# A change to a kernel

A Trainium2 kernel in raw Bass for eight cores. Each change is traced through the code before it is run; then its result is given, and at the end why.

## The inputs

The reference program's inputs, by name, type and shape, before any split over the cores:

~~~text
dense_ctx: float32 [1024, 16]
ids: int32 [1024, 32]
tbl_0: float32 [12500, 64]
tbl_1: float32 [125000, 64]
tbl_2: float32 [1250, 64]
tbl_3: float32 [125000, 64]
tbl_4: float32 [125000, 64]
tbl_5: float32 [1000, 64]
tbl_6: float32 [1250, 64]
tbl_7: float32 [1000, 64]
tbl_8: float32 [1250, 64]
tbl_9: float32 [1250, 64]
tbl_10: float32 [12500, 64]
tbl_11: float32 [1000, 64]
tbl_12: float32 [1000, 64]
tbl_13: float32 [1000, 64]
tbl_14: float32 [12500, 64]
tbl_15: float32 [1250, 64]
tbl_16: float32 [12500, 64]
tbl_17: float32 [1250, 64]
tbl_18: float32 [1250, 64]
tbl_19: float32 [1250, 64]
tbl_20: float32 [1250, 64]
tbl_21: float32 [12500, 64]
tbl_22: float32 [12500, 64]
tbl_23: float32 [1000, 64]
tbl_24: float32 [1000, 64]
tbl_25: float32 [12500, 64]
tbl_26: float32 [1000, 64]
tbl_27: float32 [1000, 64]
tbl_28: float32 [1000, 64]
tbl_29: float32 [1250, 64]
tbl_30: float32 [1250, 64]
tbl_31: float32 [1000, 64]
W_top1: float32 [208, 512]
b_top1: float32 [512]
W_top2: float32 [512, 256]
b_top2: float32 [256]
W_top3: float32 [256, 1]
L0_rec_w0: float32 [128, 1024]
L0_rec_b0: float32 [128]
L0_rec_w1: float32 [128, 2048]
L0_rec_b1: float32 [128]
~~~

## The kernel

This version passes the check below.

~~~python
from contextlib import ExitStack
import numpy as np
import concourse.bass as bass
from concourse import mybir
F32 = mybir.dt.float32
F32R = mybir.dt.float32r
I32 = mybir.dt.int32
ALU = mybir.AluOpType
ACT = mybir.ActivationFunctionType
AXIS = mybir.AxisListType
CORES = 8
P = 128
FIELDS = 32
DIM = 64
HID = 64
DIRECT = 64
OUT = HID + DIRECT
N = 512
SPT = N // DIM
HALF = FIELDS // 2
GATHERS = FIELDS * SPT // P
X_ROWS = 2 * FIELDS
GROUPS = P // FIELDS
RIGHTS = FIELDS // GROUPS
UNIT = RIGHTS // 2
LEFTS = HID // FIELDS
PLAIN = (0, 0)
SPLIT = ((0, UNIT), (1, 0), (1, UNIT))
NSPLIT = len(SPLIT)
FIRST = 1
OTHERS = slice(0, NSPLIT, 2)
LEFT0_STEP = 4
X_SLOTS = 3
OTHER_SLOTS = 2
STACK_SLOTS = 2
PAIR_TILES = 2
ALONE = 2 * PAIR_TILES
ALONE_EARLY = 2
SETS = ((2, 3, 4), (5, 6, 7))
SET_AT = (2, 8)
PAIR_ROWS = HALF * PAIR_TILES
STACK = 3 * PAIR_ROWS
EARLY_GATHERS = 12
EARLY_WRITES = 8
KIND_ALONE = UNIT
KIND_STACK = UNIT + 1
FIRST_KINDS = UNIT + 1
KINDS = FIRST_KINDS + PAIR_TILES
def build(nc, ids, table, w0_pairs, w0_stacks, w1_blocks, W_top1, W_top2, columns, dense, out):
    S = dense.shape[1]
    DENSE = dense.shape[0]
    TILES = S // SPT
    H1, H2 = W_top1.shape[1], W_top2.shape[1]
    M1, M2 = H1 // P, H2 // P
    LOW = DIRECT + DENSE
    assert FIELDS * 2 == HID == DIM and HALF * SPT == P and TILES % PAIR_TILES == 0
    assert M1 == 2 * LEFTS and M2 == 2 and LOW <= P and TILES > EARLY_GATHERS > EARLY_WRITES
    x_dram = nc.dram_tensor("x_rows", (TILES, X_ROWS, N), F32, kind="Internal").ap()
    with ExitStack() as ctx:
        def sb(name, shape, dt=F32):
            return ctx.enter_context(nc.sbuf_tensor(name, shape, dt))
        def ps(name, shape):
            return ctx.enter_context(nc.psum_tensor(name, shape, F32))
        def sem(name):
            return ctx.enter_context(nc.semaphore(name))
        id_base = sb("id_base", [P, GATHERS * TILES + GATHERS], I32)
        table_rows = sb("table_rows", [P, GATHERS * TILES], I32)
        rows = sb("rows", [P, TILES, GATHERS, DIM])
        xrot = sb("xrot", [P, X_SLOTS, RIGHTS, N])
        xoth = sb("xoth", [P, OTHER_SLOTS, N])
        xlow = sb("xlow", [P, N])
        xhigh = sb("xhigh", [P, N])
        z0 = sb("z0", [P, UNIT, N])
        za = sb("za", [P, 2, N])
        zq = sb("zq", [P, N])
        zqh = sb("zqh", [P, N], F32R)
        zql = sb("zql", [P, N], F32R)
        zps = sb("zps", [P, STACK_SLOTS, N], F32R)
        zp = sb("zp", [P, UNIT, N])
        z = sb("z", [P, NSPLIT, UNIT, N])
        zh = sb("zh", [P, NSPLIT, UNIT, N], F32R)
        zl = sb("zl", [P, NSPLIT, UNIT, N], F32R)
        sum_low = sb("sum_low", [P, S])
        sum_high = sb("sum_high", [P, S])
        w0 = sb("w0", [P, KINDS, OUT])
        wp = sb("wp", [P, PAIR_TILES, OUT], F32R)
        w1p = sb("w1p", [P, UNIT, OUT])
        w1h = sb("w1h", [P, NSPLIT, UNIT, OUT], F32R)
        w1l = sb("w1l", [P, NSPLIT, UNIT, OUT], F32R)
        cols = sb("cols", [P, columns.shape[1]])
        hA = sb("hA", [P, M1, S])
        hB = sb("hB", [P, M2, S])
        yrow = sb("yrow", [1, S])
        flat = z[:, :, :, :].rearrange("p i j n -> p i (j n)")
        w0_ab = flat[:, 1, 0:2 * FIRST_KINDS * OUT].rearrange("p (e k o) -> p e k o", e=2, k=FIRST_KINDS)
        w1s = flat[:, 2, 0:NSPLIT * UNIT * OUT].rearrange("p (i j o) -> p i j o", i=NSPLIT, j=UNIT)
        w0_st = hA[:, :, :].rearrange("p m s -> p (m s)").rearrange("p (e k o) -> p e k o", e=2, k=PAIR_TILES)
        flat_rows = rows[:, :, :, :].rearrange("p t g d -> p (t g d)")
        wA = flat_rows[:, 0:2 * H1].rearrange("p (k n) -> p k n", k=2)
        wB = flat_rows[:, 2 * H1:2 * H1 + M1 * H2].rearrange("p (m n) -> p m n", m=M1)
        bias0 = cols[:, 0:1]
        bias1 = cols[:, 1:2]
        biasA = cols[:, 2:2 + M1]
        biasB = cols[:, 2 + M1:2 + M1 + M2]
        wC = cols[:, 2 + M1 + M2:2 + M1 + 2 * M2]
        y0 = ps("y0", [P, N])
        other = ps("other", [P, N])
        y1 = ps("y1", [P, 2, N])
        topA = ps("topA", [P, 2 * LEFTS, N])
        left = topA[:, 0:LEFTS, :]
        ids_in = sem("ids_in")
        rows_known = sem("rows_known")
        gathered = [sem(f"gathered{t}") for t in range(TILES)]
        x_written = [sem(f"x_written{t}") for t in range(TILES)]
        w0_in = sem("w0_in")
        cols_in = sem("cols_in")
        w1_in = [sem(f"w1_in{i}") for i in range(2)]
        w1p_in = sem("w1p_in")
        top_in = sem("top_in")
        w0_stack_in = sem("w0_stack_in")
        w0_folded = sem("w0_folded")
        stack_folded = sem("stack_folded")
        wp_high = sem("wp_high")
        wp_low = sem("wp_low")
        w1_high = sem("w1_high")
        w1_low = sem("w1_low")
        x_start_in = [sem(f"x_start_in{h}") for h in range(2)]
        x_first_in = [sem(f"x_first_in{s}") for s in range(X_SLOTS)]
        x_second_in = [sem(f"x_second_in{s}") for s in range(X_SLOTS)]
        other_in = [sem(f"other_in{s}") for s in range(OTHER_SLOTS)]
        other_ready = sem("other_ready")
        alone_in = [sem(f"alone_in{t}") for t in range(ALONE)]
        alone_made = sem("alone_made")
        alone_late_made = sem("alone_late_made")
        set_in = sem("set_in")
        set_made = sem("set_made")
        set_high = sem("set_high")
        set_low = sem("set_low")
        stack_in = [sem(f"stack_in{s}") for s in range(STACK_SLOTS)]
        left_ready = [sem(f"left_ready{i}") for i in range(LEFTS)]
        z0_made = sem("z0_made")
        plain_made = sem("plain_made")
        z_made = [sem(f"z_made{i}") for i in range(NSPLIT)]
        z_high = [sem(f"z_high{i}") for i in range(NSPLIT)]
        z_low = [sem(f"z_low{i}") for i in range(NSPLIT)]
        l0_done = sem("l0_done")
        plain_done = sem("plain_done")
        high_done = [sem(f"high_done{i}") for i in range(NSPLIT)]
        low_done = [sem(f"low_done{i}") for i in range(NSPLIT)]
        direct_relu = sem("direct_relu")
        direct_summed = sem("direct_summed")
        last_relu = sem("last_relu")
        last_summed = sem("last_summed")
        hA_mm = sem("hA_mm")
        hA_ready = [sem(f"hA_ready{e}") for e in range(2)]
        hB_mm = sem("hB_mm")
        hB_ready = sem("hB_ready")
        y_mm = sem("y_mm")
        y_ready = sem("y_ready")
        y_out = sem("y_out")
        X_LOADS = GROUPS * 16
        OTHER_LOADS = GROUPS * 16
        STACK_LOADS = 3 * 16
        LEFT_PARTS = (2, 4)
        LOWER, UPPER = range(GROUPS // 2), range(GROUPS // 2, GROUPS)
        LAST = TILES - 1
        block = ctx.enter_context(nc.Block())
        def at_least(eng, s, value):
            if value > 0:
                eng.wait_ge(s, value)
        def view(ap, offset, dims):
            return bass.AP(ap.tensor, ap.offset + offset, [list(ap.ap[0])] + [list(d) for d in dims])
        def x_rows(t, row, dims):
            return bass.AP(x_dram.tensor, x_dram.offset + (t * X_ROWS + row) * N, [list(d) for d in dims])
        def set_pairs_before(k):
            return sum(len(s) for s in SETS[:k])
        def first_loads(t):
            return (t // X_SLOTS + (1 if t % X_SLOTS else 0)) * X_LOADS
        def second_loads(t):
            return (t // X_SLOTS + 1) * X_LOADS
        def load_x(eng, t, halves, groups=range(GROUPS)):
            s = t % X_SLOTS
            for h in halves:
                for g in groups:
                    src = x_rows(t, RIGHTS * g + UNIT * h, [[N, FIELDS], [1, UNIT * N]])
                    eng.dma_start(
                        xrot[FIELDS * g:FIELDS * (g + 1), s, UNIT * h:UNIT * (h + 1), :].rearrange("p j n -> p (j n)"),
                        src).then_inc((x_second_in if h else x_first_in)[s], 16)
        def load_start(eng, h, groups):
            n = UNIT // 2
            for g in groups:
                src = x_rows(0, RIGHTS * g + n * h, [[N, FIELDS], [1, n * N]])
                eng.dma_start(xrot[FIELDS * g:FIELDS * (g + 1), 0, n * h:n * (h + 1), :].rearrange("p j n -> p (j n)"),
                              src).then_inc(x_start_in[h], 16)
        def load_alone(eng, t):
            g = FIELDS * t
            for part, row in ((xlow, 0), (xhigh, HALF)):
                eng.dma_start(part[g:g + FIELDS, :],
                              x_rows(t, row, [[N, FIELDS], [1, N]])).then_inc(alone_in[t], 16)
        def write_x(eng, t, copy):
            dst = x_rows(t, copy * FIELDS, [[DIM, P], [HALF * N, GATHERS], [1, DIM]])
            eng.dma_start(dst, rows[:, t, :, :]).then_inc(x_written[t], 16)
        def load_other(eng, t, groups=range(GROUPS)):
            for g in groups:
                eng.dma_start(xoth[FIELDS * g:FIELDS * (g + 1), t % OTHER_SLOTS, :],
                              x_rows(t, LEFT0_STEP * g, [[N, FIELDS], [1, N]])).then_inc(other_in[t % OTHER_SLOTS], 16)
        @block.gpsimd
        def _(pool):
            pool.wait_ge(ids_in, 16)
            nc.gpsimd.tensor_tensor(
                table_rows[:].rearrange("p (t g) -> p t g", g=GATHERS),
                id_base[:, 0:GATHERS * TILES].rearrange("p (t g) -> p t g", g=GATHERS),
                view(id_base[:], GATHERS * TILES, [[0, TILES], [1, GATHERS]]),
                ALU.add).then_inc(rows_known, 1)
            pool.wait_ge(rows_known, 1)
            def gather(t, g):
                n = GATHERS * t + g
                pool.indirect_dma_start(
                    out=rows[:, t, g, :], out_offset=None, in_=table,
                    in_offset=bass.IndirectOffsetOnAxis(ap=table_rows[:, n:n + 1], axis=0),
                ).then_inc(gathered[t], 16)
            def low1(i, t):
                pool.wait_ge(z_high[i], t + 1)
                at_least(pool, low_done[i], t)
                nc.gpsimd.tensor_tensor(zl[:, i, :, :], z[:, i, :, :], zh[:, i, :, :].bitcast(F32),
                                        ALU.subtract).then_inc(z_low[i], 1)
            def products_alone_late():
                for t in range(ALONE):
                    pool.wait_ge(alone_in[t], 32)
                nc.gpsimd.tensor_tensor(za[:, 1, :], xlow[:], xhigh[:], ALU.mult).then_inc(alone_late_made, 1)
            def products_set(k):
                pool.wait_ge(set_in, 32 * set_pairs_before(k + 1))
                if k:
                    pool.wait_ge(set_high, k)
                    pool.wait_ge(set_low, k)
                mine = slice(0, PAIR_ROWS * len(SETS[k]))
                nc.gpsimd.tensor_tensor(zq[mine, :], xlow[mine, :], xhigh[mine, :], ALU.mult).then_inc(set_made, 1)
            def low_set(k):
                pool.wait_ge(set_high, k + 1)
                if k:
                    for s in range(STACK_SLOTS):
                        used = [n for n in range(SETS[0][0], SETS[k][0]) if n % STACK_SLOTS == s]
                        pool.wait_ge(stack_in[s], len(used) * STACK_LOADS)
                mine = slice(0, PAIR_ROWS * len(SETS[k]))
                nc.gpsimd.tensor_tensor(zql[mine, :], zq[mine, :], zqh[mine, :].bitcast(F32),
                                        ALU.subtract).then_inc(set_low, 1)
            for t in range(EARLY_GATHERS):
                for g in range(GATHERS):
                    gather(t, g)
            pool.wait_ge(alone_made, ALONE_EARLY)
            low1(FIRST, 0)
            gather(EARLY_GATHERS, 0)
            low1(0, 0)
            gather(EARLY_GATHERS, 1)
            products_alone_late()
            low1(2, 0)
            for t in range(1, TILES):
                if t in SET_AT:
                    products_set(SET_AT.index(t))
                low1(0, t)
                if t + EARLY_GATHERS < TILES:
                    gather(t + EARLY_GATHERS, 0)
                if t in SET_AT:
                    low_set(SET_AT.index(t))
                if t < LAST:
                    low1(1, t)
                if t + EARLY_GATHERS < TILES:
                    gather(t + EARLY_GATHERS, 1)
                if t < LAST:
                    low1(2, t)
        @block.sync
        def _(sp):
            sp.dma_start(id_base[:], ids).then_inc(ids_in, 16)
            def load_set(k):
                for m, n in enumerate(SETS[k]):
                    g = PAIR_ROWS * m
                    both = [[N, HALF], [X_ROWS * N, PAIR_TILES], [1, N]]
                    sp.dma_start(xlow[g:g + PAIR_ROWS, :], x_rows(PAIR_TILES * n, 0, both)).then_inc(set_in, 16)
                    sp.dma_start(xhigh[g:g + PAIR_ROWS, :], x_rows(PAIR_TILES * n, HALF, both)).then_inc(set_in, 16)
            def stack_pair(n):
                k = next(k for k, s in enumerate(SETS) if n in s)
                g = PAIR_ROWS * SETS[k].index(n)
                s = n % STACK_SLOTS
                sp.wait_ge(set_high, k + 1)
                sp.wait_ge(set_low, k + 1)
                if n > SETS[0][0] + 1:
                    sp.wait_ge(l0_done, PAIR_TILES * (n - 1))
                for part, source in enumerate((zqh, zqh, zql)):
                    sp.dma_start(zps[PAIR_ROWS * part:PAIR_ROWS * (part + 1), s, :].bitcast(F32),
                                 source[g:g + PAIR_ROWS, :].bitcast(F32)).then_inc(stack_in[s], 16)
            sp.wait_ge(gathered[0], 16 * GATHERS)
            write_x(sp, 0, 0)
            sp.wait_ge(x_written[0], 32)
            load_other(sp, 0, LOWER)
            load_start(sp, 0, LOWER)
            sp.wait_ge(gathered[1], 16 * GATHERS)
            for copy in range(2):
                write_x(sp, 1, copy)
            load_start(sp, 1, LOWER)
            load_alone(sp, 0)
            sp.wait_ge(x_written[1], 32)
            load_other(sp, 1, LOWER)
            load_x(sp, 1, [0], LOWER)
            load_alone(sp, 1)
            load_x(sp, 0, [1], LOWER)
            for t in range(2, 4):
                sp.wait_ge(gathered[t], 16 * GATHERS)
                for copy in range(2):
                    write_x(sp, t, copy)
            load_x(sp, 1, [1])
            sp.wait_ge(x_written[2], 32)
            sp.wait_ge(other_ready, 1)
            load_other(sp, 2)
            load_alone(sp, 2)
            sp.wait_ge(x_written[3], 32)
            load_alone(sp, 3)
            load_x(sp, 2, range(2))
            for t in range(4, EARLY_WRITES):
                sp.wait_ge(gathered[t], 16 * GATHERS)
                for copy in range(2):
                    write_x(sp, t, copy)
            for t in range(TILES):
                if t + EARLY_WRITES < TILES:
                    sp.wait_ge(gathered[t + EARLY_WRITES], 16 * GATHERS)
                    for copy in range(2):
                        write_x(sp, t + EARLY_WRITES, copy)
                if t + 1 in SET_AT:
                    k = SET_AT.index(t + 1)
                    for m in SETS[k]:
                        for u in range(PAIR_TILES * m, PAIR_TILES * (m + 1)):
                            sp.wait_ge(x_written[u], 32)
                    if k:
                        sp.wait_ge(set_made, k)
                    else:
                        sp.wait_ge(alone_made, ALONE_EARLY)
                        sp.wait_ge(alone_late_made, 1)
                    load_set(k)
                n = t // PAIR_TILES + 1
                if t % PAIR_TILES == 0 and ALONE <= PAIR_TILES * n < TILES:
                    stack_pair(n)
                if t + X_SLOTS < TILES:
                    u = t + X_SLOTS
                    sp.wait_ge(x_written[u], 32)
                    sp.wait_ge(other_ready, u - OTHER_SLOTS + 1)
                    load_other(sp, u)
                    sp.wait_ge(plain_made, 2 * (t + 1))
                    sp.wait_ge(z_made[1], t + 1)
                    load_x(sp, u, [0])
                    sp.wait_ge(z_made[0], t + 1)
                    sp.wait_ge(z_made[2], t + 1)
                    load_x(sp, u, [1])
                if t == TILES - X_SLOTS:
                    for u in range(TILES):
                        sp.wait_ge(x_written[u], 32)
                    sp.dma_start(sum_low[DIRECT:LOW, :], dense).then_inc(top_in, 16)
                    sp.dma_start(wA[0:LOW, 0, :], W_top1[0:LOW, :]).then_inc(top_in, 16)
                    sp.dma_start(wA[:, 1, :], W_top1[LOW:LOW + OUT, :]).then_inc(top_in, 16)
                    sp.dma_start(wB, W_top2.rearrange("(m p) n -> p m n", p=P)).then_inc(top_in, 16)
            sp.wait_ge(y_ready, 1)
            sp.dma_start(out.rearrange("b a -> a b"), yrow[0:1, :]).then_inc(y_out, 16)
            sp.wait_ge(y_out, 16)
        @block.scalar
        def _(act):
            def place_other(t):
                act.wait_ge(other_in[t % OTHER_SLOTS], (t // OTHER_SLOTS + 1) * OTHER_LOADS)
                at_least(act, z0_made, 2 * t)
                nc.scalar.activation(other[:], xoth[:, t % OTHER_SLOTS, :], ACT.Copy).then_inc(other_ready, 1)
            def hidden_out(t, i):
                act.wait_ge(l0_done, t + 1)
                if i == 0:
                    at_least(act, plain_made, 2 * t)
                    at_least(act, z_made[0], t)
                else:
                    at_least(act, z_made[1], t)
                    at_least(act, z_made[2], t)
                pieces = ((0, 0, HID), (HID, 0, HID)) if i == 0 else tuple(
                    (FIELDS * g, FIELDS * (1 - g % 2), FIELDS) for g in range(GROUPS))
                for dst, h, n in pieces:
                    nc.scalar.activation(left[dst:dst + n, i, :], y0[DIRECT + h:DIRECT + h + n, :], ACT.Relu,
                                         bias=bias0[DIRECT + h:DIRECT + h + n, :]).then_inc(left_ready[i], 1)
            def direct_out(t):
                act.wait_ge(l0_done, t + 1)
                nc.scalar.activation(y0[0:DIRECT, :], y0[0:DIRECT, :], ACT.Relu,
                                     bias=bias0[0:DIRECT, :]).then_inc(direct_relu, 1)
            def last_out(t):
                act.wait_ge(low_done[NSPLIT - 1], t + 1)
                nc.scalar.activation(y1[:, t % 2, :], y1[:, t % 2, :], ACT.Relu, bias=bias1).then_inc(last_relu, 1)
            def round1(i, t):
                act.wait_ge(z_made[i], t + 1)
                at_least(act, high_done[i], t)
                at_least(act, z_low[i], t)
                nc.scalar.activation(zh[:, i, :, :], z[:, i, :, :], ACT.Copy).then_inc(z_high[i], 1)
            def round_set(k):
                act.wait_ge(set_made, k + 1)
                if k:
                    for s in range(STACK_SLOTS):
                        used = [n for n in range(SETS[0][0], SETS[k][0]) if n % STACK_SLOTS == s]
                        act.wait_ge(stack_in[s], len(used) * STACK_LOADS)
                rows_of = slice(0, PAIR_ROWS * len(SETS[k]))
                nc.scalar.activation(zqh[rows_of, :], zq[rows_of, :], ACT.Copy).then_inc(set_high, 1)
            act.wait_ge(ids_in, 16)
            nc.scalar.activation(hB[:, 0, 0:1], id_base[:, 0:1].bitcast(F32), ACT.Copy)
            act.dma_start(w0_ab, w0_pairs).then_inc(w0_in, 16)
            act.wait_ge(gathered[0], 16 * GATHERS)
            write_x(act, 0, 1)
            act.dma_start(w1p[:], w1_blocks[:, 0, :, :]).then_inc(w1p_in, 16)
            act.dma_start(cols[:], columns).then_inc(cols_in, 16)
            act.wait_ge(x_written[0], 32)
            load_other(act, 0, UPPER)
            load_start(act, 0, UPPER)
            load_start(act, 1, UPPER)
            act.dma_start(w1s[:, FIRST, :, :], w1_blocks[:, 1 + FIRST, :, :]).then_inc(w1_in[0], 16)
            load_x(act, 0, [1], UPPER)
            place_other(0)
            act.wait_ge(x_written[1], 32)
            load_other(act, 1, UPPER)
            load_x(act, 1, [0], UPPER)
            act.dma_start(w1s[:, OTHERS, :, :], w1_blocks[:, 1 + OTHERS.start:1 + OTHERS.stop:OTHERS.step, :, :]).then_inc(w1_in[1], 16)
            act.dma_start(w0_st, w0_stacks).then_inc(w0_stack_in, 16)
            act.wait_ge(w1_in[0], 16)
            nc.scalar.activation(w1h[:, FIRST, :, :], w1s[:, FIRST, :, :], ACT.Copy).then_inc(w1_high, 1)
            place_other(1)
            act.wait_ge(cols_in, 16)
            hidden_out(0, 0)
            direct_out(0)
            hidden_out(0, 1)
            round1(FIRST, 0)
            act.wait_ge(w1_in[1], 16)
            nc.scalar.activation(w1h[:, OTHERS, :, :], w1s[:, OTHERS, :, :], ACT.Copy).then_inc(w1_high, 1)
            round1(0, 0)
            round1(2, 0)
            place_other(2)
            hidden_out(1, 0)
            direct_out(1)
            hidden_out(1, 1)
            act.wait_ge(stack_folded, 1)
            nc.scalar.activation(wp[0:STACK, :, :], w0[0:STACK, KIND_STACK:KINDS, :], ACT.Copy).then_inc(wp_high, 1)
            for t in range(1, TILES):
                round1(0, t)
                if t + 2 < TILES:
                    place_other(t + 2)
                if t in SET_AT:
                    round_set(SET_AT.index(t))
                round1(1, t)
                round1(2, t)
                if t + 1 < TILES:
                    hidden_out(t + 1, 0)
                    direct_out(t + 1)
                    hidden_out(t + 1, 1)
                last_out(t - 1)
            last_out(LAST)
            for m in range(0, M1, 2):
                act.wait_ge(hA_mm, m + 1)
                nc.scalar.activation(hA[:, m, :], topA[:, m, 0:S], ACT.Relu,
                                     bias=biasA[:, m:m + 1]).then_inc(hA_ready[0], 1)
            for m in range(M2):
                act.wait_ge(hB_mm, m + 1)
                nc.scalar.activation(hB[:, m, :], (y0 if m else other)[:, 0:S], ACT.Relu,
                                     bias=biasB[:, m:m + 1]).then_inc(hB_ready, 1)
            act.wait_ge(y_mm, 1)
            nc.scalar.activation(yrow[0:1, :], y1[0:1, 0, 0:S], ACT.Copy).then_inc(y_ready, 1)
        @block.vector
        def _(dve):
            def low_weights(units, n):
                dve.wait_ge(w1_high, n)
                nc.vector.tensor_tensor(w1l[:, units, :, :], w1s[:, units, :, :], w1h[:, units, :, :].bitcast(F32),
                                        ALU.subtract).then_inc(w1_low, 1)
            def low_stack():
                dve.wait_ge(wp_high, 1)
                mine = slice(PAIR_ROWS, 2 * PAIR_ROWS)
                nc.vector.tensor_tensor(wp[mine, :, :], w0[mine, KIND_STACK:KINDS, :], wp[mine, :, :].bitcast(F32),
                                        ALU.subtract).then_inc(wp_low, 1)
            def products_alone(t):
                dve.wait_ge(alone_in[t], 32)
                mine = slice(FIELDS * t, FIELDS * (t + 1))
                nc.vector.tensor_tensor(za[mine, 0, :], xlow[mine, :], xhigh[mine, :], ALU.mult).then_inc(alone_made, 1)
            def products0(t, halves=range(2)):
                s = t % X_SLOTS
                if t:
                    dve.wait_ge(x_first_in[s], first_loads(t))
                else:
                    dve.wait_ge(x_start_in[halves[0]], X_LOADS)
                dve.wait_ge(other_ready, t + 1)
                at_least(dve, l0_done, t)
                n = UNIT // 2 * len(halves)
                mine = slice(halves[0] * UNIT // 2, halves[0] * UNIT // 2 + n)
                nc.vector.tensor_tensor(z0[:, mine, :], view(other[:], 0, [[0, n], [1, N]]),
                                        xrot[:, s, mine, :], ALU.mult).then_inc(z0_made, len(halves))
            def operands(unit, t):
                i, first = unit
                s = t % X_SLOTS
                dve.wait_ge(left_ready[i], (t + 1) * LEFT_PARTS[i])
                if first:
                    dve.wait_ge(x_second_in[s], second_loads(t))
                elif t:
                    dve.wait_ge(x_first_in[s], first_loads(t))
                else:
                    for h in range(2):
                        dve.wait_ge(x_start_in[h], X_LOADS)
                return view(left[:, i, :], 0, [[0, UNIT], [1, N]]), xrot[:, s, first:first + UNIT, :]
            def products_plain(t, halves):
                n = UNIT // halves
                hidden, x = operands(PLAIN, t)
                at_least(dve, plain_done, t)
                for h in range(halves):
                    mine = slice(n * h, n * (h + 1))
                    nc.vector.tensor_tensor(zp[:, mine, :], hidden[:, mine, :], x[:, mine, :],
                                            ALU.mult).then_inc(plain_made, 2 // halves)
            def products1(i, t):
                hidden, x = operands(SPLIT[i], t)
                at_least(dve, z_low[i], t)
                nc.vector.tensor_tensor(z[:, i, :, :], hidden, x, ALU.mult).then_inc(z_made[i], 1)
            def low1(i, t):
                dve.wait_ge(z_high[i], t + 1)
                at_least(dve, low_done[i], t)
                nc.vector.tensor_tensor(zl[:, i, :, :], z[:, i, :, :], zh[:, i, :, :].bitcast(F32),
                                        ALU.subtract).then_inc(z_low[i], 1)
            def sum_direct(t):
                dve.wait_ge(direct_relu, t + 1)
                nc.vector.reduce_sum(sum_low[0:DIRECT, t * SPT:(t + 1) * SPT],
                                     y0[0:DIRECT, :].rearrange("p (a d) -> p a d", d=DIM),
                                     axis=AXIS.X).then_inc(direct_summed, 1)
            def sum_last(t):
                dve.wait_ge(last_relu, t + 1)
                nc.vector.reduce_sum(sum_high[:, t * SPT:(t + 1) * SPT],
                                     y1[:, t % 2, :].rearrange("p (a d) -> p a d", d=DIM),
                                     axis=AXIS.X).then_inc(last_summed, 1)
            dve.wait_ge(w0_in, 16)
            nc.vector.tensor_tensor(w0[:, 0:FIRST_KINDS, :], w0_ab[:, 0, :, :], w0_ab[:, 1, :, :], ALU.add).then_inc(w0_folded, 1)
            dve.wait_ge(w0_folded, 1)
            nc.vector.tensor_copy(w0[0:FIELDS, 0, :], w0_ab[0:FIELDS, 0, 0, :]).then_inc(w0_folded, 1)
            for half in range(2):
                products0(0, [half])
            products_alone(0)
            low_weights(FIRST, 1)
            products_plain(0, 2)
            products0(1)
            sum_direct(0)
            products1(FIRST, 0)
            products_alone(1)
            products1(0, 0)
            low_weights(OTHERS, 2)
            dve.wait_ge(w1_low, 2)
            products1(2, 0)
            dve.wait_ge(w0_stack_in, 16)
            nc.vector.tensor_tensor(w0[:, KIND_STACK:KINDS, :], w0_st[:, 0, :, :], w0_st[:, 1, :, :],
                                    ALU.add).then_inc(stack_folded, 1)
            low_stack()
            for t in range(1, TILES):
                if t + 1 < TILES:
                    products0(t + 1)
                sum_direct(t)
                products1(0, t)
                if t > 1:
                    sum_last(t - 2)
                products_plain(t, 1)
                products1(1, t)
                products1(2, t)
            sum_last(LAST - 1)
            low1(1, LAST)
            low1(2, LAST)
            sum_last(LAST)
            for m in range(1, M1, 2):
                dve.wait_ge(hA_mm, m + 1)
                nc.vector.tensor_scalar(hA[:, m, :], topA[:, m, 0:S], biasA[:, m:m + 1], 0.0, op0=ALU.add,
                                        op1=ALU.max).then_inc(hA_ready[1], 1)
        @block.tensor
        def _(pe):
            def layer0(t):
                if t:
                    for i in range(LEFTS):
                        pe.wait_ge(left_ready[i], t * LEFT_PARTS[i])
                    pe.wait_ge(direct_summed, t)
                for j in range(UNIT):
                    pe.wait_ge(z0_made, 2 * t + j * 2 // UNIT + 1)
                    nc.tensor.matmul(y0[:], w0[:, j, :], z0[:, j, :], start=(j == 0), stop=False)
                if t < ALONE:
                    late = t >= ALONE_EARLY
                    if late:
                        pe.wait_ge(alone_late_made, 1)
                    else:
                        pe.wait_ge(alone_made, t + 1)
                    mine = slice(FIELDS * t, FIELDS * t + HALF)
                    mm = nc.tensor.matmul(y0[:], w0[mine, KIND_ALONE, :], za[mine, 1 if late else 0, :],
                                          start=False, stop=True)
                else:
                    n = t // PAIR_TILES
                    s = n % STACK_SLOTS
                    pe.wait_ge(stack_in[s], len([m for m in range(SETS[0][0], n + 1) if m % STACK_SLOTS == s]) * STACK_LOADS)
                    mm = nc.tensor.matmul(y0[:], wp[0:STACK, t % PAIR_TILES, :], zps[0:STACK, s, :], start=False, stop=True)
                mm.then_inc(l0_done, 1)
            def layer1_plain(t):
                at_least(pe, last_summed, t - 1)
                for j in range(UNIT):
                    pe.wait_ge(plain_made, 2 * t + j * 2 // UNIT + 1)
                    mm = nc.tensor.matmul(y1[:, t % 2, :], w1p[:, j, :], zp[:, j, :], start=(j == 0), stop=False)
                mm.then_inc(plain_done, 1)
            def layer1_high(i, t):
                pe.wait_ge(z_high[i], t + 1)
                for j in range(UNIT):
                    for w in (w1h, w1l):
                        mm = nc.tensor.matmul(y1[:, t % 2, :], w[:, i, j, :], zh[:, i, j, :], start=False, stop=False)
                mm.then_inc(high_done[i], 1)
            def layer1_low(i, t):
                pe.wait_ge(z_low[i], t + 1)
                for j in range(UNIT):
                    mm = nc.tensor.matmul(y1[:, t % 2, :], w1h[:, i, j, :], zl[:, i, j, :], start=False,
                                          stop=(i == NSPLIT - 1 and j == UNIT - 1))
                mm.then_inc(low_done[i], 1)
            pe.wait_ge(w0_folded, 2)
            layer0(0)
            pe.wait_ge(w1p_in, 16)
            layer1_plain(0)
            layer0(1)
            pe.wait_ge(w1_low, 1)
            layer1_high(FIRST, 0)
            pe.wait_ge(w1_low, 2)
            layer1_high(0, 0)
            layer1_low(FIRST, 0)
            layer1_high(2, 0)
            layer1_low(0, 0)
            for t in range(1, TILES):
                if t + 1 == ALONE:
                    pe.wait_ge(wp_low, 1)
                if t + 1 < TILES:
                    layer0(t + 1)
                layer1_plain(t)
                layer1_low(2, t - 1)
                layer1_high(0, t)
                layer1_low(0, t)
                layer1_high(1, t)
                layer1_high(2, t)
                if t == LAST:
                    pe.wait_ge(top_in, 4 * 16)
                    pe.wait_ge(direct_summed, TILES)
                    pe.wait_ge(plain_made, 2 * TILES)
                    for i in range(NSPLIT):
                        pe.wait_ge(z_made[i], TILES)
                    for m in range(M1):
                        nc.tensor.matmul(topA[:, m, 0:S], wA[0:LOW, 0, m * P:(m + 1) * P], sum_low[0:LOW, :],
                                         start=True, stop=False)
                layer1_low(1, t)
            layer1_low(2, LAST)
            pe.wait_ge(last_summed, TILES)
            for m in range(M1):
                nc.tensor.matmul(topA[:, m, 0:S], wA[:, 1, m * P:(m + 1) * P], sum_high[:], start=False,
                                 stop=True).then_inc(hA_mm, 1)
            for a in range(M1):
                pe.wait_ge(hA_ready[a % 2], a // 2 + 1)
                for m in range(M2):
                    mm = nc.tensor.matmul((y0 if m else other)[:, 0:S], wB[:, a, m * P:(m + 1) * P], hA[:, a, :],
                                          start=(a == 0), stop=(a == M1 - 1))
                    if a == M1 - 1:
                        mm.then_inc(hB_mm, 1)
            for m in range(M2):
                pe.wait_ge(hB_ready, m + 1)
                mm = nc.tensor.matmul(y1[0:1, 0, 0:S], wC[:, m:m + 1], hB[:, m, :],
                                      start=(m == 0), stop=(m == M2 - 1))
            mm.then_inc(y_mm, 1)
def pair_fields():
    g, q = (a.reshape(P, 1) for a in np.unravel_index(np.arange(P), (GROUPS, FIELDS)))
    j = np.arange(UNIT).reshape(1, UNIT)
    left = np.broadcast_to((LEFT0_STEP * g + q) % FIELDS, (P, UNIT))
    right = (RIGHTS * g + j + q) % FIELDS
    r, tile = (a.reshape(P, 1) for a in np.unravel_index(np.arange(P) % PAIR_ROWS, (HALF, PAIR_TILES)))
    mine = (tile == np.arange(PAIR_TILES).reshape(1, PAIR_TILES)) & (np.arange(P).reshape(P, 1) < STACK)
    alone = q < HALF
    left = np.concatenate([left, np.where(alone, q, FIELDS), np.where(mine, r, FIELDS)], axis=1)
    right = np.concatenate([right, np.where(alone, q + HALF, FIELDS), np.where(mine, r + HALF, FIELDS)], axis=1)
    return left, right
def kernel(**inputs):
    import concourse.bacc as bacc
    from concourse.bass_utils import run_bass_kernel_spmd
    a = {name: np.asarray(value) for name, value in inputs.items()}
    ids, dense = a["ids"], a["dense_ctx"]
    B = ids.shape[0]
    S = B // CORES
    TILES = S // SPT
    tables = [a[f"tbl_{f}"] for f in range(FIELDS)]
    table = np.concatenate(tables, axis=0)
    starts = np.cumsum([0] + [t.shape[0] for t in tables[:-1]]).astype(np.int32)
    base = np.repeat(starts.reshape(GATHERS, HALF), SPT, axis=1).T
    def direct_first(w):
        return np.concatenate([w[HID:], w[:HID]], axis=0)
    w0 = direct_first(a["L0_rec_w0"]).reshape(OUT, FIELDS, FIELDS)
    w0 = np.pad(w0, ((0, 0), (0, 1), (0, 1))).transpose(1, 2, 0)
    left, right = pair_fields()
    both = np.stack([w0[left, right], w0[right, left]], axis=1)
    w0_pairs = np.ascontiguousarray(both[:, :, :FIRST_KINDS])
    w0_stacks = np.ascontiguousarray(both[:, :, FIRST_KINDS:])
    w1 = a["L0_rec_w1"].reshape(OUT, HID, FIELDS).transpose(1, 2, 0)
    g, q = (v.reshape(P, 1) for v in np.unravel_index(np.arange(P), (GROUPS, FIELDS)))
    j = np.arange(UNIT).reshape(1, UNIT)
    units = [w1[FIELDS * ((g + i) % LEFTS) + q, (RIGHTS * g + first + j + q) % FIELDS] for i, first in (PLAIN,) + SPLIT]
    w1_blocks = np.ascontiguousarray(np.stack(units, axis=1))
    W1 = a["W_top1"]
    W_top1 = np.concatenate([W1[:DIRECT], W1[DIRECT + OUT:], W1[DIRECT:DIRECT + OUT]], axis=0)
    W_top2 = np.ascontiguousarray(a["W_top2"])
    columns = np.concatenate([direct_first(a["L0_rec_b0"]).reshape(P, 1), a["L0_rec_b1"].reshape(P, 1),
                              a["b_top1"].reshape(-1, P).T, a["b_top2"].reshape(-1, P).T,
                              a["W_top3"].reshape(-1, P).T], axis=1)
    columns = np.ascontiguousarray(columns)
    maps = []
    for core in range(CORES):
        mine = slice(core * S, (core + 1) * S)
        by_row = ids[mine].reshape(TILES, SPT, GATHERS, HALF).transpose(3, 1, 0, 2).reshape(P, TILES * GATHERS)
        maps.append({"in_ids": np.ascontiguousarray(np.concatenate([by_row, base], axis=1)),
                     "in_table": table, "in_w0": w0_pairs, "in_w0_stacks": w0_stacks, "in_w1": w1_blocks, "in_W_top1": W_top1,
                     "in_W_top2": W_top2, "in_columns": columns,
                     "in_dense": np.ascontiguousarray(dense[mine].T)})
    nc = bacc.Bacc("TRN2", target_bir_lowering=False)
    aps = {name: nc.dram_tensor(name, v.shape, mybir.dt.from_np(v.dtype), kind="ExternalInput").ap()
           for name, v in maps[0].items()}
    out = nc.dram_tensor("out_y", (S, 1), F32, kind="ExternalOutput").ap()
    build(nc, aps["in_ids"], aps["in_table"], aps["in_w0"], aps["in_w0_stacks"], aps["in_w1"], aps["in_W_top1"], aps["in_W_top2"],
          aps["in_columns"], aps["in_dense"], out)
    r = run_bass_kernel_spmd(nc, maps, core_ids=list(range(CORES)))
    return np.concatenate([r.results[core]["out_y"] for core in range(CORES)], axis=0)
~~~

## The check

Each version is built for the chip and then run in the instruction-level simulator with its race detector on. The run must end, and the outputs must be finite and agree with the reference within bounds. A version can fail by a data race, a semaphore race, a deadlock, NaN or inf, wrong values, a read of memory that it has not written, or a refusal by the build. The simulator fills memory that was never written with NaN and refuses most reads of bytes that still belong to an earlier tile. The race detector takes semaphore waits and drains, with what follows from them, as order. Queue order serves between TensorE's matmuls and transposes, except in the row-tile case below; on another engine it does not order a compute instruction's write after an earlier compute instruction's read, whatever the distance. It also counts as data races, when nothing orders them, two engines on one PSUM bank and 32-partition quadrant, reads included; two matmuls from different row tiles of one tiling mode into one bank and quadrant; and two Pool instructions in which different Q7 cores both read or both write the same 16 partitions, the cores being counted from each operand's start partition. A wait on an engine's compute instruction covers its earlier compute instructions. Most reads of SBUF or PSUM bytes last written under another tensor's name are refused, padding included.

## Change 1, to the kernel above

~~~diff
--- before.py
+++ after.py
@@ -46,7 +46,7 @@
 KIND_STACK = UNIT + 1
 FIRST_KINDS = UNIT + 1
 KINDS = FIRST_KINDS + PAIR_TILES
-def build(nc, ids, table, w0_pairs, w0_stacks, w1_blocks, W_top1, W_top2, columns, dense, out):
+def build(nc, ids, table, spreads, w0_pairs, w0_stacks, w1_blocks, W_top1, W_top2, columns, dense, out):
     S = dense.shape[1]
     DENSE = dense.shape[0]
     TILES = S // SPT
@@ -68,6 +68,8 @@
         rows = sb("rows", [P, TILES, GATHERS, DIM])
         xrot = sb("xrot", [P, X_SLOTS, RIGHTS, N])
         xoth = sb("xoth", [P, OTHER_SLOTS, N])
+        x32 = sb("x32", [FIELDS, N])
+        turns = sb("turns", [FIELDS, 1 + UNIT, P])
         xlow = sb("xlow", [P, N])
         xhigh = sb("xhigh", [P, N])
         z0 = sb("z0", [P, UNIT, N])
@@ -108,6 +110,7 @@
         y1 = ps("y1", [P, 2, N])
         topA = ps("topA", [P, 2 * LEFTS, N])
         left = topA[:, 0:LEFTS, :]
+        spread = [y1[:, 0, :], y1[:, 1, :]] + [topA[:, LEFTS + m, :] for m in range(2)]
         ids_in = sem("ids_in")
         rows_known = sem("rows_known")
         gathered = [sem(f"gathered{t}") for t in range(TILES)]
@@ -124,7 +127,10 @@
         wp_low = sem("wp_low")
         w1_high = sem("w1_high")
         w1_low = sem("w1_low")
-        x_start_in = [sem(f"x_start_in{h}") for h in range(2)]
+        spreads_in = sem("spreads_in")
+        x32_in = sem("x32_in")
+        x_spread = sem("x_spread")
+        x_copied = sem("x_copied")
         x_first_in = [sem(f"x_first_in{s}") for s in range(X_SLOTS)]
         x_second_in = [sem(f"x_second_in{s}") for s in range(X_SLOTS)]
         other_in = [sem(f"other_in{s}") for s in range(OTHER_SLOTS)]
@@ -186,12 +192,11 @@
                     eng.dma_start(
                         xrot[FIELDS * g:FIELDS * (g + 1), s, UNIT * h:UNIT * (h + 1), :].rearrange("p j n -> p (j n)"),
                         src).then_inc((x_second_in if h else x_first_in)[s], 16)
-        def load_start(eng, h, groups):
-            n = UNIT // 2
-            for g in groups:
-                src = x_rows(0, RIGHTS * g + n * h, [[N, FIELDS], [1, n * N]])
-                eng.dma_start(xrot[FIELDS * g:FIELDS * (g + 1), 0, n * h:n * (h + 1), :].rearrange("p j n -> p (j n)"),
-                              src).then_inc(x_start_in[h], 16)
+        def load_x32(eng, g):
+            mine = slice(HALF * g, HALF * (g + 1))
+            eng.dma_start(x32[mine, :].rearrange("f (s d) -> f s d", d=DIM), rows[:, 0, g, :]).then_inc(x32_in, 16)
+        def other_loads(t):
+            return (t // OTHER_SLOTS + t % OTHER_SLOTS) * OTHER_LOADS
         def load_alone(eng, t):
             g = FIELDS * t
             for part, row in ((xlow, 0), (xhigh, HALF)):
@@ -289,27 +294,26 @@
                     sp.dma_start(zps[PAIR_ROWS * part:PAIR_ROWS * (part + 1), s, :].bitcast(F32),
                                  source[g:g + PAIR_ROWS, :].bitcast(F32)).then_inc(stack_in[s], 16)
             sp.wait_ge(gathered[0], 16 * GATHERS)
-            write_x(sp, 0, 0)
-            sp.wait_ge(x_written[0], 32)
-            load_other(sp, 0, LOWER)
-            load_start(sp, 0, LOWER)
+            load_x32(sp, 0)
+            for copy in range(2):
+                write_x(sp, 0, copy)
             sp.wait_ge(gathered[1], 16 * GATHERS)
             for copy in range(2):
                 write_x(sp, 1, copy)
-            load_start(sp, 1, LOWER)
+            sp.wait_ge(x_written[0], 32)
             load_alone(sp, 0)
+            load_x(sp, 0, [1])
             sp.wait_ge(x_written[1], 32)
-            load_other(sp, 1, LOWER)
-            load_x(sp, 1, [0], LOWER)
+            load_other(sp, 1)
             load_alone(sp, 1)
-            load_x(sp, 0, [1], LOWER)
+            load_x(sp, 1, [0])
             for t in range(2, 4):
                 sp.wait_ge(gathered[t], 16 * GATHERS)
                 for copy in range(2):
                     write_x(sp, t, copy)
             load_x(sp, 1, [1])
             sp.wait_ge(x_written[2], 32)
-            sp.wait_ge(other_ready, 1)
+            sp.wait_ge(z0_made, UNIT)
             load_other(sp, 2)
             load_alone(sp, 2)
             sp.wait_ge(x_written[3], 32)
@@ -362,8 +366,8 @@
         @block.scalar
         def _(act):
             def place_other(t):
-                act.wait_ge(other_in[t % OTHER_SLOTS], (t // OTHER_SLOTS + 1) * OTHER_LOADS)
-                at_least(act, z0_made, 2 * t)
+                act.wait_ge(other_in[t % OTHER_SLOTS], other_loads(t))
+                act.wait_ge(z0_made, UNIT * t)
                 nc.scalar.activation(other[:], xoth[:, t % OTHER_SLOTS, :], ACT.Copy).then_inc(other_ready, 1)
             def hidden_out(t, i):
                 act.wait_ge(l0_done, t + 1)
@@ -398,43 +402,40 @@
                         act.wait_ge(stack_in[s], len(used) * STACK_LOADS)
                 rows_of = slice(0, PAIR_ROWS * len(SETS[k]))
                 nc.scalar.activation(zqh[rows_of, :], zq[rows_of, :], ACT.Copy).then_inc(set_high, 1)
+            act.dma_start(turns[:], spreads).then_inc(spreads_in, 16)
             act.wait_ge(ids_in, 16)
             nc.scalar.activation(hB[:, 0, 0:1], id_base[:, 0:1].bitcast(F32), ACT.Copy)
             act.dma_start(w0_ab, w0_pairs).then_inc(w0_in, 16)
             act.wait_ge(gathered[0], 16 * GATHERS)
-            write_x(act, 0, 1)
+            load_x32(act, 1)
             act.dma_start(w1p[:], w1_blocks[:, 0, :, :]).then_inc(w1p_in, 16)
             act.dma_start(cols[:], columns).then_inc(cols_in, 16)
-            act.wait_ge(x_written[0], 32)
-            load_other(act, 0, UPPER)
-            load_start(act, 0, UPPER)
-            load_start(act, 1, UPPER)
             act.dma_start(w1s[:, FIRST, :, :], w1_blocks[:, 1 + FIRST, :, :]).then_inc(w1_in[0], 16)
-            load_x(act, 0, [1], UPPER)
-            place_other(0)
-            act.wait_ge(x_written[1], 32)
-            load_other(act, 1, UPPER)
-            load_x(act, 1, [0], UPPER)
+            act.dma_start(w0_st, w0_stacks).then_inc(w0_stack_in, 16)
             act.dma_start(w1s[:, OTHERS, :, :], w1_blocks[:, 1 + OTHERS.start:1 + OTHERS.stop:OTHERS.step, :, :]).then_inc(w1_in[1], 16)
-            act.dma_start(w0_st, w0_stacks).then_inc(w0_stack_in, 16)
+            act.wait_ge(x_spread, 1)
+            nc.scalar.activation(xoth[:, 0, :], other[:], ACT.Copy).then_inc(other_ready, 1)
+            for j in range(UNIT):
+                act.wait_ge(x_spread, j + 2)
+                nc.scalar.activation(xrot[:, 0, j, :], spread[j], ACT.Copy).then_inc(x_copied, 1)
             act.wait_ge(w1_in[0], 16)
             nc.scalar.activation(w1h[:, FIRST, :, :], w1s[:, FIRST, :, :], ACT.Copy).then_inc(w1_high, 1)
-            place_other(1)
+            act.wait_ge(stack_folded, 1)
+            nc.scalar.activation(wp[0:STACK, :, :], w0[0:STACK, KIND_STACK:KINDS, :], ACT.Copy).then_inc(wp_high, 1)
+            act.wait_ge(w1_in[1], 16)
+            nc.scalar.activation(w1h[:, OTHERS, :, :], w1s[:, OTHERS, :, :], ACT.Copy).then_inc(w1_high, 1)
             act.wait_ge(cols_in, 16)
             hidden_out(0, 0)
+            place_other(1)
             direct_out(0)
             hidden_out(0, 1)
             round1(FIRST, 0)
-            act.wait_ge(w1_in[1], 16)
-            nc.scalar.activation(w1h[:, OTHERS, :, :], w1s[:, OTHERS, :, :], ACT.Copy).then_inc(w1_high, 1)
             round1(0, 0)
+            place_other(2)
             round1(2, 0)
-            place_other(2)
             hidden_out(1, 0)
             direct_out(1)
             hidden_out(1, 1)
-            act.wait_ge(stack_folded, 1)
-            nc.scalar.activation(wp[0:STACK, :, :], w0[0:STACK, KIND_STACK:KINDS, :], ACT.Copy).then_inc(wp_high, 1)
             for t in range(1, TILES):
                 round1(0, t)
                 if t + 2 < TILES:
@@ -474,18 +475,18 @@
                 dve.wait_ge(alone_in[t], 32)
                 mine = slice(FIELDS * t, FIELDS * (t + 1))
                 nc.vector.tensor_tensor(za[mine, 0, :], xlow[mine, :], xhigh[mine, :], ALU.mult).then_inc(alone_made, 1)
-            def products0(t, halves=range(2)):
+            def products0_start():
+                dve.wait_ge(other_ready, 1)
+                for j in range(UNIT):
+                    dve.wait_ge(x_spread, j + 2)
+                    nc.vector.tensor_tensor(z0[:, j, :], xoth[:, 0, :], spread[j], ALU.mult).then_inc(z0_made, 1)
+            def products0(t):
                 s = t % X_SLOTS
-                if t:
-                    dve.wait_ge(x_first_in[s], first_loads(t))
-                else:
-                    dve.wait_ge(x_start_in[halves[0]], X_LOADS)
+                dve.wait_ge(x_first_in[s], first_loads(t))
                 dve.wait_ge(other_ready, t + 1)
-                at_least(dve, l0_done, t)
-                n = UNIT // 2 * len(halves)
-                mine = slice(halves[0] * UNIT // 2, halves[0] * UNIT // 2 + n)
-                nc.vector.tensor_tensor(z0[:, mine, :], view(other[:], 0, [[0, n], [1, N]]),
-                                        xrot[:, s, mine, :], ALU.mult).then_inc(z0_made, len(halves))
+                dve.wait_ge(l0_done, t)
+                nc.vector.tensor_tensor(z0[:], view(other[:], 0, [[0, UNIT], [1, N]]), xrot[:, s, 0:UNIT, :],
+                                        ALU.mult).then_inc(z0_made, UNIT)
             def operands(unit, t):
                 i, first = unit
                 s = t % X_SLOTS
@@ -495,8 +496,7 @@
                 elif t:
                     dve.wait_ge(x_first_in[s], first_loads(t))
                 else:
-                    for h in range(2):
-                        dve.wait_ge(x_start_in[h], X_LOADS)
+                    dve.wait_ge(x_copied, UNIT)
                 return view(left[:, i, :], 0, [[0, UNIT], [1, N]]), xrot[:, s, first:first + UNIT, :]
             def products_plain(t, halves):
                 n = UNIT // halves
@@ -529,23 +529,22 @@
             nc.vector.tensor_tensor(w0[:, 0:FIRST_KINDS, :], w0_ab[:, 0, :, :], w0_ab[:, 1, :, :], ALU.add).then_inc(w0_folded, 1)
             dve.wait_ge(w0_folded, 1)
             nc.vector.tensor_copy(w0[0:FIELDS, 0, :], w0_ab[0:FIELDS, 0, 0, :]).then_inc(w0_folded, 1)
-            for half in range(2):
-                products0(0, [half])
+            products0_start()
             products_alone(0)
             low_weights(FIRST, 1)
-            products_plain(0, 2)
-            products0(1)
-            sum_direct(0)
-            products1(FIRST, 0)
-            products_alone(1)
-            products1(0, 0)
-            low_weights(OTHERS, 2)
-            dve.wait_ge(w1_low, 2)
-            products1(2, 0)
             dve.wait_ge(w0_stack_in, 16)
             nc.vector.tensor_tensor(w0[:, KIND_STACK:KINDS, :], w0_st[:, 0, :, :], w0_st[:, 1, :, :],
                                     ALU.add).then_inc(stack_folded, 1)
             low_stack()
+            low_weights(OTHERS, 2)
+            products_plain(0, 2)
+            products0(1)
+            products_alone(1)
+            sum_direct(0)
+            products1(FIRST, 0)
+            products1(0, 0)
+            dve.wait_ge(w1_low, 2)
+            products1(2, 0)
             for t in range(1, TILES):
                 if t + 1 < TILES:
                     products0(t + 1)
@@ -572,7 +571,7 @@
                         pe.wait_ge(left_ready[i], t * LEFT_PARTS[i])
                     pe.wait_ge(direct_summed, t)
                 for j in range(UNIT):
-                    pe.wait_ge(z0_made, 2 * t + j * 2 // UNIT + 1)
+                    pe.wait_ge(z0_made, UNIT * t + j + 1)
                     nc.tensor.matmul(y0[:], w0[:, j, :], z0[:, j, :], start=(j == 0), stop=False)
                 if t < ALONE:
                     late = t >= ALONE_EARLY
@@ -607,6 +606,15 @@
                     mm = nc.tensor.matmul(y1[:, t % 2, :], w1h[:, i, j, :], zl[:, i, j, :], start=False,
                                           stop=(i == NSPLIT - 1 and j == UNIT - 1))
                 mm.then_inc(low_done[i], 1)
+            def spread_x():
+                nc.tensor.matmul(other[:], turns[:, 0, :], x32[:],
+                                 start=True, stop=True).then_inc(x_spread, 1)
+                for j in range(UNIT):
+                    nc.tensor.matmul(spread[j], turns[:, 1 + j, :], x32[:],
+                                     start=True, stop=True).then_inc(x_spread, 1)
+            pe.wait_ge(spreads_in, 16)
+            pe.wait_ge(x32_in, GATHERS * 16)
+            spread_x()
             pe.wait_ge(w0_folded, 2)
             layer0(0)
             pe.wait_ge(w1p_in, 16)
@@ -693,6 +701,9 @@
     j = np.arange(UNIT).reshape(1, UNIT)
     units = [w1[FIELDS * ((g + i) % LEFTS) + q, (RIGHTS * g + first + j + q) % FIELDS] for i, first in (PLAIN,) + SPLIT]
     w1_blocks = np.ascontiguousarray(np.stack(units, axis=1))
+    m = np.arange(P)
+    turned = [(LEFT0_STEP * (m // FIELDS) + m) % FIELDS] + [(RIGHTS * (m // FIELDS) + k + m) % FIELDS for k in range(UNIT)]
+    spreads = np.stack([np.arange(FIELDS).reshape(FIELDS, 1) == f for f in turned], axis=1).astype(np.float32)
     W1 = a["W_top1"]
     W_top1 = np.concatenate([W1[:DIRECT], W1[DIRECT + OUT:], W1[DIRECT:DIRECT + OUT]], axis=0)
     W_top2 = np.ascontiguousarray(a["W_top2"])
@@ -705,14 +716,14 @@
         mine = slice(core * S, (core + 1) * S)
         by_row = ids[mine].reshape(TILES, SPT, GATHERS, HALF).transpose(3, 1, 0, 2).reshape(P, TILES * GATHERS)
         maps.append({"in_ids": np.ascontiguousarray(np.concatenate([by_row, base], axis=1)),
-                     "in_table": table, "in_w0": w0_pairs, "in_w0_stacks": w0_stacks, "in_w1": w1_blocks, "in_W_top1": W_top1,
+                     "in_table": table, "in_spreads": spreads, "in_w0": w0_pairs, "in_w0_stacks": w0_stacks, "in_w1": w1_blocks, "in_W_top1": W_top1,
                      "in_W_top2": W_top2, "in_columns": columns,
                      "in_dense": np.ascontiguousarray(dense[mine].T)})
     nc = bacc.Bacc("TRN2", target_bir_lowering=False)
     aps = {name: nc.dram_tensor(name, v.shape, mybir.dt.from_np(v.dtype), kind="ExternalInput").ap()
            for name, v in maps[0].items()}
     out = nc.dram_tensor("out_y", (S, 1), F32, kind="ExternalOutput").ap()
-    build(nc, aps["in_ids"], aps["in_table"], aps["in_w0"], aps["in_w0_stacks"], aps["in_w1"], aps["in_W_top1"], aps["in_W_top2"],
+    build(nc, aps["in_ids"], aps["in_table"], aps["in_spreads"], aps["in_w0"], aps["in_w0_stacks"], aps["in_w1"], aps["in_W_top1"], aps["in_W_top2"],
           aps["in_columns"], aps["in_dense"], out)
     r = run_bass_kernel_spmd(nc, maps, core_ids=list(range(CORES)))
     return np.concatenate([r.results[core]["out_y"] for core in range(CORES)], axis=0)
~~~

### Trace

1. Hunks in order.
   - `build` and `kernel`: a new input `spreads`, shape [32, 5, 128].
   - New SBUF: `x32` [32, 512] and `turns` [32, 5, 128]. New name `spread`: the banks `y1[0]`, `y1[1]`, `topA[2]`, `topA[3]`.
   - Semaphores: `x_start_in` (two) goes; `spreads_in`, `x32_in`, `x_spread`, `x_copied` come.
   - `load_start` becomes `load_x32`; `other_loads` is new.
   - Sync queue: the start loads of tile 0 are replaced, and `load_other(2)` waits on `z0_made`.
   - Scalar queue: copies of `other` and `spread[j]` into `xoth` and `xrot`; the weight rounding moves earlier; `place_other` has new counts.
   - Vector queue: `products0_start`; `z0_made` now rises by 4 per tile; the order is changed.
   - Tensor queue: `spread_x` before layer 0, with new `z0_made` waits.

2. Constants: GROUPS = 4, RIGHTS = 8, UNIT = 4, GATHERS = 2. `SETS` names pairs up to 7 and `stack_pair` looks each up, while `wA` and `wB` need 2048 elements of `rows` if M1 = 4; TILES = 16 and S = 128 fit both. Fixed buffers come to roughly 177 KiB, those that scale with S to about 13 KiB, and the new ones add 2048 + 2560 bytes. That gives about 194 KiB against roughly 208 usable. PSUM is 1 + 1 + 2 + 4 = 8 banks, unchanged.

3. Is `x32` loaded correctly? `rows[:, 0, g, :]` has partition p = 8f + s, from `transpose(3, 1, 0, 2)`. The destination is 16 partitions, viewed as [16, 8, 64], filled in the order f, s, d. Only dim 0 steps partitions. The shapes differ, with equal element counts; `load_set` already pairs [32, 512] with a [16, 2, 512] source. Each queue waits `gathered[0]` ≥ 32. PE waits `x32_in` ≥ 32, which needs both loads, and `spreads_in` ≥ 16. All bytes read by `spread_x` are written.

4. Are the matmuls legal and right? `lhsT` is [32, 128], `rhs` is [32, 512], both fp32 from partition 0; the output is [128, 512] fp32, one bank. Column m of `turned[0]` selects field (4·(m//32) + m) mod 32, and m mod 32 = q, which matches `load_other`. The others select 8g + k + q, which matches `load_x`. One nonzero per column selects the value. All five use the same row position, so no different row tiles meet in one bank.

5. `x_spread` runs 1 after `other` and j + 2 after `spread[j]`, all from PE in program order. Scalar waits 1, copies `other` to `xoth[:, 0]` and raises `other_ready` to 1. Vector waits `other_ready` ≥ 1 before reading `xoth`. That SBUF read is ordered.

6. Now the two readers of each spread bank. Scalar: `act.wait_ge(x_spread, j + 2)`, then an activation reading `spread[j]` into `xrot[:, 0, j, :]`, raising `x_copied`. Vector: `dve.wait_ge(x_spread, j + 2)`, then `tensor_tensor` reading `xoth[:, 0]` and `spread[j]`, raising `z0_made`. Does anything order them? For j = 0 both touch `y1[:, 0, :]`, partitions 0 to 127. Before its read Vector has `other_ready` ≥ 1, which covers Scalar only through the copy of `other`; the spread copy follows that. Vector's first wait on `x_copied` is in `operands` for `products_plain(0, 2)`, after all four products. Scalar's first wait on `z0_made` is in `place_other(1)`, after all four copies; its `l0_done` wait in `hidden_out(0, 0)` is also later. Neither side waits for the other.

7. The same holds for j = 1 on `y1[1]` and j = 2, 3 on `topA[2]` and `topA[3]`. All four quadrants are read by both. The Trainium skill's page "PSUM — Partial Sum Buffer" says that ScalarE and VectorE accesses to one bank and quadrant at once collide, reads against reads included. The check counts this as a data race. It needs no particular timing: the order is absent from the semaphores.

8. Could something fail earlier? Vector reaches `products0_start` after `w0_in` and `w0_folded`; Scalar reaches its copies after issuing DMAs and `x_spread`. No cycle: PE's `spread_x` depends only on DMAs.

9. Later uses of those banks. `layer1_plain(0)` overwrites `y1[0]` after `plain_made`, whose producer waited `x_copied` ≥ 4 and came after the z0 products in Vector's order; PE also waited on `z0_made` in `layer0(0)`. `y1[1]` follows the same chain, and `topA[2]`, `topA[3]` are written only in the top matmuls.

10. `other` is rewritten by `place_other(1)`, a Scalar write after a Scalar read. `act.wait_ge(z0_made, UNIT * t)` is 4, and Vector raised that after observing `other_ready` ≥ 1, so the read is covered.

11. `other_loads`: t = 1 gives 64 on slot 1, t = 2 gives 64 on slot 0, t = 3 gives 128 on slot 1, t = 14 gives 7·64. Slot 0 has no load for tile 0, so these counts match. `load_other(2)` waits `z0_made` ≥ 4, after Vector's reads of `xoth` slot 0.
    `first_loads(3)` = 64: tile 0 never raised `x_first_in[0]`, and still does not.

12. Moved weight work: Vector waits `w1_high` 1, folds the stack, then waits `wp_high`; Scalar raises `w1_high` 1, waits `stack_folded`, raises `wp_high`, then `w1_high` 2. These interleave. Then `hidden_out(0, 0)` needs `l0_done` 1, fed by products already made. `products0(1)` needs `other_ready` 2, raised right after `hidden_out(0, 0)`. `products1(2, 0)` overwrites `w1s` only after `w1_low` ≥ 2. `products1(FIRST, 0)` overwrites `w0_ab` after `l0_done` 1, which PE reaches behind `w0_folded` 2. No deadlock shows.

13. Weighing: build, values and progress look sound. The one fault is the pair of unordered readers on the spread banks, present at j = 0 on every schedule as far as the detector's ordering goes. The forecast is a data race in PSUM, first between Scalar's copy and Vector's product on `y1[:, 0, :]`.

Verdict before the run: it fails with a data race (chance of passing: 4 in 100).

### Result

The version failed with a data race.

~~~text
PsumBankConflict: PSUM bank conflict (core 0): Activation READ(y1) and the earlier DVE READ(y1) both use PSUM bank 2, partitions 0-31, and nothing orders them: the earlier instruction is DVE instruction #3 and engine Activation is only synchronized with DVE instructions through #0.
Prior Instruction I-1252 : DVE TensorTensor wait:S[x_spread]>=2 out=[dt.float32@z0_set:[[2048, 128], [1, 512]]] in=[dt.float32@xoth_set:[[1024, 128], [1, 512]], dt.float32@y1_set:[[1024, 128], [1, 512]]] op=AluOpType.mult  update:S[z0_made]++1
Current Instruction I-731 : ACT Activation wait:S[x_spread]>=2 out=[dt.float32@xrot_set:[[12288, 128], [1, 512]]] in=[dt.float32@y1_set:[[1024, 128], [1, 512]], 0, 1, 0] func=ActivationFunctionType.Copy  update:S[x_copied]++1
~~~

## Trying a fix

Step 6 found it: I-1252, the Vector product (DVE #3), and I-731, the Scalar copy, both wait only for `x_spread` >= 2 before reading `y1`, bank 2. Step 7 covers the other banks. Making each product wait for its copy through `x_copied` orders all four pairs.

~~~diff
--- before.py
+++ after.py
@@ -479,5 +479,5 @@
                 dve.wait_ge(other_ready, 1)
                 for j in range(UNIT):
-                    dve.wait_ge(x_spread, j + 2)
+                    dve.wait_ge(x_copied, j + 1)
                     nc.vector.tensor_tensor(z0[:, j, :], xoth[:, 0, :], spread[j], ALU.mult).then_inc(z0_made, 1)
             def products0(t):
~~~

Copy j raises `x_copied` to j + 1 after its own wait for `x_spread`, so the product follows both the copy and the matmul. Scalar may then read bank j + 1 while Vector reads bank j, which are different banks. Scalar's four copies need no Vector result, so no cycle arises, and no space is added. The remaining risk is a second fault among the reordered weight steps or the new counts, where none shows. Chance of passing: 90 in 100.

The patched version passed the check.

The run confirms that the order through `x_copied` clears the race and that the version ends with right values; it was not run on a chip. The patch cures the fault and gives up only the overlap of copy j with product j. All four banks share the loop, so no other place needs mending. "both wait only for `x_spread` >= 2" is too strong: Vector had also waited for `other_ready` >= 1.

## Why change 1 failed

The deciding rule, stated by the check and by the Trainium skill's page on PSUM, is that two engines may not be unordered on one bank and quadrant, reads included. Before the change, DMA filled the start of `xrot` in SBUF for tile 0, so no PSUM bank had these two readers; Vector's read of `other` followed Scalar's write through `other_ready`.

A chip would be harmed too if the reads overlap, which can happen, since the same count of `x_spread` is the last wait of both: the page measured read against read as an error with mostly wrong data. Chip: not run.

The trace in hindsight. The forecast was right. Step 6 decided it, step 7 added the rule that reads count, and step 13 named the exact pair on `y1[:, 0, :]`; these hold. Recounted: the SBUF sum near 194 KiB, `other_loads` of 64, 64, 128 and 7·64, and `first_loads(3)` = 64. Steps 8 and 12 found no deadlock; the first run stopped at the race and could not settle that, but the patched version, with one wait changed, ran to its end. The trace named no second fault, and the run of the patched version showed none.

To carry over. When a change has TensorE fill a PSUM bank and both ScalarE and VectorE then read one quadrant of it, at the same columns or not, check that semaphore waits order the two readers, directly or through another engine; a shared wait on the matmul orders neither against the other.
